# Rework of the third layer's third group, its weight split, and its output sum (pool, vector, scalar and tensor engines)

A Trainium2 kernel in raw Bass, reviewed for correctness before it was run.

## The reference

~~~python
import numpy as np
import jax
import jax.numpy as jnp
def _softmax(x, axis=-1):
    return jax.nn.softmax(x, axis=axis)
def _gelu(x):
    return jax.nn.gelu(x, approximate=True)
def _silu(x):
    return jax.nn.silu(x)
def _sigmoid(x):
    return jax.nn.sigmoid(x)
def _layernorm(x, axis=-1, eps=1e-05):
    m = jnp.mean(x, axis=axis, keepdims=True)
    v = jnp.var(x, axis=axis, keepdims=True)
    return (x - m) / jnp.sqrt(v + eps)
def _scatter_add(tgt, idx, src, axis=0):
    return tgt.at[idx].add(src)
def _segment_sum(src, seg, n):
    return jax.ops.segment_sum(src, seg, n)
kernel_name = 'mk_rec_standalone_d1_rec_r8_745814'
def setup_inputs(seed: int=0):
    np.random.seed(seed)
    _w = jnp.asarray
    def _rec_inputs():
        import jax
        import jax.numpy as jnp
        _rk = jax.random.key(seed)
        r_x0 = -0.000292821 + 1.00034 * jax.random.normal(jax.random.fold_in(_rk, 1), (512, 32, 64), jnp.float32)
        return r_x0
    r_x0 = _rec_inputs()
    def _L0_rec_setup():
        import jax, jax.numpy as jnp
        import numpy as np
        B, M, D = (256, 32, 64)
        SIZES = (128, 128, 128)
        def _cin(x0, Ws, bs):
            h = x0
            outs = []
            n = len(Ws)
            for i in range(n):
                H = h.shape[1]
                Wk = Ws[i].reshape(Ws[i].shape[0], H, M)
                xk = jax.nn.relu(jnp.einsum('bhd,bmd,ohm->bod', h, x0, Wk) + bs[i][None, :, None])
                if i != n - 1:
                    half = xk.shape[1] // 2
                    outs.append(xk[:, :half])
                    h = xk[:, half:]
                else:
                    outs.append(xk)
            return jnp.concatenate([o.sum(axis=-1) for o in outs], axis=1)
        key = jax.random.key(seed)
        ks = jax.random.split(key, 7)
        x0 = jax.random.normal(ks[0], (B, M, D), dtype=jnp.float32)
        inp = {'x0': x0}
        prev = M
        for i, s in enumerate(SIZES):
            inp[f'W{i + 1}'] = jax.random.normal(ks[1 + 2 * i], (s, prev * M), dtype=jnp.float32) * 0.05
            inp[f'b{i + 1}'] = jnp.zeros((s,), dtype=jnp.float32)
            prev = s // 2 if i != len(SIZES) - 1 else s
        return inp
    _L0_rec_all = _L0_rec_setup()
    _L0_rec_in = {k: v for k, v in _L0_rec_all.items() if k in ('W1', 'b1', 'W2', 'b2', 'W3', 'b3')}
    del _L0_rec_all
    return {'r_x0': r_x0, 'L0_rec_W1': _L0_rec_in['W1'], 'L0_rec_b1': _L0_rec_in['b1'], 'L0_rec_W2': _L0_rec_in['W2'], 'L0_rec_b2': _L0_rec_in['b2'], 'L0_rec_W3': _L0_rec_in['W3'], 'L0_rec_b3': _L0_rec_in['b3']}
def reference(r_x0, L0_rec_W1, L0_rec_b1, L0_rec_W2, L0_rec_b2, L0_rec_W3, L0_rec_b3):
    import jax
    import jax.numpy as jnp
    def _L0_rec_ref(x0, W1, b1, W2, b2, W3, b3):
        import jax, jax.numpy as jnp
        import numpy as np
        B, M, D = (256, 32, 64)
        SIZES = (128, 128, 128)
        def _cin(x0, Ws, bs):
            h = x0
            outs = []
            n = len(Ws)
            for i in range(n):
                H = h.shape[1]
                Wk = Ws[i].reshape(Ws[i].shape[0], H, M)
                xk = jax.nn.relu(jnp.einsum('bhd,bmd,ohm->bod', h, x0, Wk) + bs[i][None, :, None])
                if i != n - 1:
                    half = xk.shape[1] // 2
                    outs.append(xk[:, :half])
                    h = xk[:, half:]
                else:
                    outs.append(xk)
            return jnp.concatenate([o.sum(axis=-1) for o in outs], axis=1)
        return _cin(x0, (W1, W2, W3), (b1, b2, b3))
    y = _L0_rec_ref(r_x0, L0_rec_W1, L0_rec_b1, L0_rec_W2, L0_rec_b2, L0_rec_W3, L0_rec_b3)
    return y
_drawn_inputs = setup_inputs
def setup_inputs(seed=0):
    import zlib
    import numpy as np
    out = dict(_drawn_inputs(seed))
    spreads = {'L0_rec_b1': (0.0, 0.34), 'L0_rec_b2': (0.0, 0.398), 'L0_rec_b3': (0.0, 0.358)}
    factors = {}
    for name, (base, spread) in spreads.items():
        noise = np.random.default_rng([zlib.crc32(name.encode()), seed]).standard_normal(out[name].shape)
        drawn = base * np.exp(spread * noise) if base else spread * noise
        out[name] = jnp.asarray(drawn.astype(out[name].dtype))
    for name, factor in factors.items():
        out[name] = (out[name] * factor).astype(out[name].dtype)
    return out
~~~

## The kernel before

This version passed the check below.

~~~python
import concourse.bass as bass
from concourse import mybir
from contextlib import ExitStack
import numpy as np
B, M, D = 512, 32, 64
HID, OUT = 64, 128
TOK = B * D
T = 512
BT = T // D
TILES = TOK // T
BLK = 32
NB = 128 // BLK
XC = M // NB
G = 4
ROWS = 128 + XC
Q = 4
MIXED = 2
PARTS = {1: 2, 2: 1}
HEADS = 2
WARM = 3, 2
HEAD = G + 1
FIRST = 2
XSLOTS, PSLOTS, HSLOTS, LSLOTS = 4, 4, 4, 3
BANKS = 2
BLOCKS = B // 128
def x_rows():
    n = np.arange(ROWS)
    return (n % BLK + XC * (n // BLK)) % M
def shift_rows():
    p = np.arange(128)[:, None]
    return p % BLK, x_rows()[p + np.arange(XC)[None, :]]
def live(t):
    return 0 <= t < TILES
def kind(i, layer, q):
    if layer == 0:
        return "plain" if i < HEADS else "pool"
    return ("vector", "pool", "mixed" if PARTS[layer] else "plain", "pool")[q]
def parts(i, layer, q):
    k = kind(i, layer, q)
    return slice(G, G) if k == "plain" else slice(G - PARTS[layer], G) if k == "mixed" else slice(0, G)
def chunk_order(layer):
    whole = [G * MIXED + c for c in range(G - PARTS[layer])]
    return [c for c in range(G * Q) if c not in whole] + whole
ORDER = {layer: chunk_order(layer) for layer in (1, 2)}
NP = {layer: G * (Q - 1) + PARTS[layer] for layer in (1, 2)}
def spread_by_act(t):
    return t == 0
GROUPS = [(i, layer, q) for i in range(TILES + 2) for layer in range(3) if live(i - layer)
          for q in range(Q if layer else 1)]
def numbered(*kinds):
    return {g: n for n, g in enumerate(g for g in GROUPS if kind(*g) in kinds)}
POOL_NO, VECTOR_NO, PLAIN_NO = numbered("pool", "mixed"), numbered("vector"), numbered("plain", "mixed")
SPLIT_NO, SLOT_NO = numbered("pool", "vector", "mixed"), numbered("pool", "plain", "mixed")
SPLITS, SLOTTED = list(SPLIT_NO), list(SLOT_NO)
LAYER_NO = {u: n for n, u in enumerate((i, layer) for i in range(TILES + 2) for layer in range(3) if live(i - layer))}
LAYERS = list(LAYER_NO)
USE_NO = {u: n for n, u in enumerate((i, layer, lay) for i in range(TILES + 2) for layer in range(3) if live(i - layer)
                                     for lay in range(2 if layer else 1))}
USES = list(USE_NO)
def cin_kernel(nc, xrows, xdup, w1, w1t, w2, w3, bias, ident_in, out):
    f32, f32r = mybir.dt.float32, mybir.dt.float32r
    ALU, ACT, AX = mybir.AluOpType, mybir.ActivationFunctionType, mybir.AxisListType
    ctx = ExitStack()
    with ctx:
        def sb(name, shape, dt=f32):
            return ctx.enter_context(nc.sbuf_tensor(name, shape, dt))
        def ps(name, shape):
            return ctx.enter_context(nc.psum_tensor(name, shape, f32))
        def sem(name):
            return ctx.enter_context(nc.semaphore(name))
        W5 = sb("W5", [128, OUT])
        W1H, W1L = sb("W1H", [128, G, OUT], f32r), sb("W1L", [128, G, OUT], f32r)
        WF = {n: sb(f"WF{n}", [128, G * Q - NP[n], OUT]) for n in (1, 2)}
        WH = {n: sb(f"WH{n}", [128, NP[n], OUT], f32r) for n in (1, 2)}
        WL = {n: sb(f"WL{n}", [128, NP[n], OUT], f32r) for n in (1, 2)}
        bias_sb = sb("bias_sb", [128, 3])
        ident = sb("ident", [128, 128])
        X = sb("X", [128, XSLOTS, XC, T])
        XD = sb("XD", [128, T])
        H = [sb("H2", [128, 2, T]), sb("H3", [128, 2, T])]
        ZN = sb("ZN", [128, T])
        ZS = sb("ZS", [128, PSLOTS, G, T])
        ZH = sb("ZH", [128, HSLOTS, G, T], f32r)
        ZL = sb("ZL", [128, LSLOTS, G, T], f32r)
        R12 = sb("R12", [128, T])
        R3 = sb("R3", [128, T])
        S12 = sb("S12", [128, B + BT])
        S3 = sb("S3", [128, B])
        W1 = X[:, 2, 0, :].rearrange("p (g o) -> p g o", g=G)
        W1T = X[:, 2, 1, :].rearrange("p (g o) -> p g o", g=G)
        staged = X[:, 3, :, :].rearrange("p j (g o) -> p (j g) o", g=G)
        WS = {1: staged[:, 0:NP[1], :], 2: staged[:, NP[1]:NP[1] + NP[2], :]}
        OUTS = X[:, 0, 0:2, :].rearrange("p a (b c) -> p (a b) c", b=2)
        ACC = [ps(f"ACC{n}", [128, T]) for n in range(BANKS)]
        HP = [ps(f"HP{n}", [128, T]) for n in range(BANKS)]
        ZP = ps("ZP", [128, G, T])
        TR = [ZP[:, n, :] for n in range(BLOCKS)]
        w1_loaded, w5_loaded = sem("w1_loaded"), sem("w5_loaded")
        ws_loaded = [sem("ws_loaded2"), sem("ws_loaded3")]
        wf_loaded = [sem("wf_loaded2"), sem("wf_loaded3")]
        bias_loaded, ident_loaded = sem("bias_loaded"), sem("ident_loaded")
        w1_summed, w1_high, w1_low = sem("w1_summed"), sem("w1_high"), sem("w1_low")
        w_high, w_low = sem("w_high"), sem("w_low")
        cleared, blank = sem("cleared"), sem("blank")
        x_rest, first_ready = sem("x_rest"), sem("first_ready")
        x_head = [sem(f"x_head{n}") for n in range(HEADS)]
        x_loaded = [sem(f"x_loaded{n}") for n in range(XSLOTS)]
        xd_loaded = sem("xd_loaded")
        lay1_loaded = [sem("lay1_loaded2"), sem("lay1_loaded3")]
        operand_copied = sem("operand_copied")
        narrow_ready, narrow_used = sem("narrow_ready"), sem("narrow_used")
        product_ready, vector_ready = sem("product_ready"), sem("vector_ready")
        plain_used = sem("plain_used")
        high_ready, high_used = sem("high_ready"), sem("high_used")
        low_by_pool, low_by_dve, low_used = sem("low_by_pool"), sem("low_by_dve"), sem("low_used")
        direct_done = [sem("direct_done2"), sem("direct_done3")]
        hidden_done = [sem("hidden_done2"), sem("hidden_done3")]
        relu_done = [sem(f"relu_done{n}") for n in range(3)]
        sums12, sums3 = sem("sums12"), sem("sums3")
        tr_done, tr12_done = sem("tr_done"), sem("tr12_done")
        outs_ready, out12_ready, stored = sem("outs_ready"), sem("out12_ready"), sem("stored")
        block = ctx.enter_context(nc.Block())
        def wait_low(engine, g):
            if kind(*g) == "vector":
                engine.wait_ge(low_by_dve, VECTOR_NO[g] + 1)
            else:
                engine.wait_ge(low_by_pool, POOL_NO[g] + 1)
        def wait_relu(engine, i, layer):
            engine.wait_ge(relu_done[layer], i - layer + 1)
        def spread_hidden(engine, t, layer):
            engine.wait_ge(hidden_done[layer], t + 1)
            lay0, lay1 = H[layer][:, 0, :], H[layer][:, 1, :]
            src = HID if layer == 0 else 0
            rows = lay0[src:src + HID, :]
            engine.dma_start(lay1[BLK:BLK + HID, :], rows).then_inc(lay1_loaded[layer], 16)
            engine.dma_start(lay1[0:BLK, :], rows[BLK:HID, :]).then_inc(lay1_loaded[layer], 16)
            engine.dma_start(lay1[128 - BLK:128, :], rows[0:BLK, :]).then_inc(lay1_loaded[layer], 16)
        @block.sync
        def _(sp):
            def load_x(t):
                src = bass.AP(xrows.tensor, t * ROWS * T, [[T, 128], [1, XC * T]])
                to = X[:, t % XSLOTS, :, :].rearrange("p j t -> p (j t)")
                sp.dma_start(to, src).then_inc(x_loaded[t % XSLOTS], 16)
            def load_x_part(t, first, end, landed):
                src = bass.AP(xrows.tensor, (t * ROWS + first) * T, [[T, 128], [1, (end - first) * T]])
                to = X[:, t, first:end, :].rearrange("p j t -> p (j t)")
                sp.dma_start(to, src).then_inc(landed, 16)
            def load_xd(t):
                if t >= 1:
                    sp.wait_ge(operand_copied, USE_NO[t - 1, 0, 0] + 1)
                sp.dma_start(XD[:, :], xdup[t, :, :]).then_inc(xd_loaded, 16)
            def load_weights(w, wd):
                n = NP[w + 1]
                sp.dma_start(WS[w + 1], wd[:, 0:n, :]).then_inc(ws_loaded[w], 16)
                sp.dma_start(WF[w + 1][:, :, :], wd[:, n:G * Q, :]).then_inc(wf_loaded[w], 16)
            load_xd(0)
            load_x_part(0, 0, FIRST, x_head[0])
            sp.dma_start(W1, w1[:, 0:G, :]).then_inc(w1_loaded, 16)
            sp.dma_start(W1T, w1t).then_inc(w1_loaded, 16)
            load_x_part(0, FIRST, HEAD, x_rest)
            sp.dma_start(W5[:, :], w1[:, G, :]).then_inc(w5_loaded, 16)
            sp.dma_start(bias_sb[:, :], bias).then_inc(bias_loaded, 16)
            load_xd(1)
            load_x_part(1, 0, HEAD, x_head[1])
            load_weights(0, w2)
            load_x_part(0, HEAD, XC, x_loaded[0])
            load_x_part(1, HEAD, XC, x_loaded[1])
            load_weights(1, w3)
            sp.dma_start(ident[:, :], ident_in).then_inc(ident_loaded, 16)
            for i in range(TILES + 2):
                t = i + 1
                if live(t) and t >= HEADS:
                    load_xd(t)
                    if t == 2:
                        sp.wait_ge(w1_low, 1)
                        sp.wait_ge(plain_used, HEADS)
                    if t == 3:
                        sp.wait_ge(w_low, 2)
                    if t >= XSLOTS:
                        sp.wait_ge(product_ready, SLOT_NO[t - XSLOTS + 2, 2, Q - 1] + 1)
                    load_x(t)
                if live(i) and not spread_by_act(i):
                    spread_hidden(sp, i, 0)
                if live(i - 1) and not spread_by_act(i - 1):
                    spread_hidden(sp, i - 1, 1)
            for n in range(BLOCKS - 1):
                sp.wait_ge(outs_ready, n + 1)
                sp.dma_start(out[128 * n:128 * n + 128, :], OUTS[:, n, :]).then_inc(stored, 16)
            last = BLOCKS - 1
            sp.wait_ge(out12_ready, 1)
            sp.dma_start(out[128 * last:B, 0:OUT], OUTS[:, last, 0:OUT]).then_inc(stored, 16)
            sp.wait_ge(outs_ready, BLOCKS)
            sp.dma_start(out[128 * last:B, OUT:2 * OUT], OUTS[:, last, OUT:2 * OUT]).then_inc(stored, 16)
            sp.wait_ge(stored, 16 * (BLOCKS + 1))
        @block.vector
        def _(dve):
            nc.vector.memset(S12[HID:2 * HID, 0:BT], 0.0).then_inc(cleared, 1)
            nc.vector.memset(S12[0:HID, B:B + BT], 0.0).then_inc(cleared, 1)
            def sum_w1():
                dve.wait_ge(w1_loaded, 32)
                w = W1[:, 1:G, :]
                nc.vector.tensor_tensor(w, w, W1T[:, 1:G, :], ALU.add).then_inc(w1_summed, 1)
            def low_w1():
                dve.wait_ge(w1_high, 1)
                nc.vector.tensor_tensor(W1L[:, :, :], W1, W1H[:, :, :], ALU.subtract).then_inc(w1_low, 1)
            def low_weights(w):
                dve.wait_ge(w_high, w + 1)
                nc.vector.tensor_tensor(WL[w + 1][:, :, :], WS[w + 1], WH[w + 1][:, :, :], ALU.subtract).then_inc(w_low, 1)
            def h_over(u, chunks):
                bank = HP[u % BANKS][:, :]
                p, c = bank.ap
                return bass.AP(bank.tensor, bank.offset, [list(p), [0, chunks], list(c)])
            def product(i, layer, q):
                g = i, layer, q
                t, u = i - layer, USE_NO[i, layer, q // 2]
                dve.wait_ge(operand_copied, u + 1)
                if layer == 0:
                    if i < HEADS:
                        dve.wait_ge(x_head[i], 16)
                    else:
                        dve.wait_ge(x_loaded[i % XSLOTS], 16 * (i // XSLOTS + 1))
                if layer == 1 and q == 1 and t < HEADS:
                    dve.wait_ge(x_loaded[t], 16)
                h = h_over(u, G)
                x = X[:, t % XSLOTS, G * (q % 2):G * (q % 2) + G, :]
                if kind(*g) == "vector":
                    if VECTOR_NO[g] >= 1:
                        dve.wait_ge(low_by_dve, VECTOR_NO[g])
                    nc.vector.tensor_tensor(ZP[:, :, :], h, x, ALU.mult).then_inc(vector_ready, 1)
                    return
                m = SLOT_NO[g]
                if g == (0, 0, 0):
                    c = slice(0, FIRST)
                    nc.vector.tensor_tensor(ZS[:, m, c, :], h_over(u, FIRST), x[:, c, :], ALU.mult).then_inc(first_ready, 1)
                    sum_w1()
                    dve.wait_ge(x_rest, 16)
                    c = slice(FIRST, G)
                    nc.vector.tensor_tensor(ZS[:, m, c, :], h_over(u, G - FIRST), x[:, c, :],
                                            ALU.mult).then_inc(product_ready, 1)
                    return
                if m >= PSLOTS:
                    before = SLOTTED[m - PSLOTS]
                    if kind(*before) != "pool":
                        dve.wait_ge(plain_used, PLAIN_NO[before] + 1)
                    if kind(*before) != "plain":
                        dve.wait_ge(low_by_pool, POOL_NO[before] + 1)
                nc.vector.tensor_tensor(ZS[:, m % PSLOTS, :, :], h, x, ALU.mult).then_inc(product_ready, 1)
            def narrow(i):
                u = USE_NO[i, 0, 0]
                if i >= 1:
                    dve.wait_ge(narrow_used, i)
                nc.vector.tensor_tensor(ZN[:, :], HP[u % BANKS][:, :], X[:, i % XSLOTS, G, :],
                                        ALU.mult).then_inc(narrow_ready, 1)
            def low(i, layer, q):
                n = SPLIT_NO[i, layer, q]
                if n >= LSLOTS:
                    dve.wait_ge(low_used, n - LSLOTS + 1)
                dve.wait_ge(high_ready, n + 1)
                nc.vector.tensor_tensor(ZL[:, n % LSLOTS, :, :], ZP[:, :, :], ZH[:, n % HSLOTS, :, :],
                                        ALU.subtract).then_inc(low_by_dve, 1)
            def sum12(i):
                lo, hi = (0 if live(i) else HID), (2 * HID if live(i - 1) else HID)
                if live(i):
                    dve.wait_ge(relu_done[0], i + 1)
                if live(i - 1):
                    dve.wait_ge(relu_done[1], i)
                nc.vector.reduce_sum(S12[lo:hi, BT * i:BT * i + BT],
                                     R12[lo:hi, :].rearrange("p (b d) -> p b d", d=D), AX.X).then_inc(sums12, 1)
            def sum3(t):
                dve.wait_ge(relu_done[2], t + 1)
                nc.vector.reduce_sum(S3[:, BT * t:BT * t + BT],
                                     R3[:, :].rearrange("p (b d) -> p b d", d=D), AX.X).then_inc(sums3, 1)
            def gather12(n):
                if n < BLOCKS - 1:
                    dve.wait_ge(tr_done, n + 1)
                else:
                    dve.wait_ge(tr12_done, BLOCKS)
                tr, o = TR[n], OUTS[:, n, :]
                nc.vector.tensor_copy(o[:, 0:HID], tr[:, 0:HID])
                last = nc.vector.tensor_copy(o[:, HID:2 * HID], tr[:, OUT + HID:2 * OUT])
                if n == BLOCKS - 1:
                    last.then_inc(out12_ready, 1)
            def gather3(n):
                dve.wait_ge(tr_done, n + 1)
                nc.vector.tensor_copy(OUTS[:, n, OUT:2 * OUT], TR[n][:, 2 * OUT:3 * OUT]).then_inc(outs_ready, 1)
            for i in range(TILES + 3):
                if live(i):
                    product(i, 0, 0)
                    narrow(i)
                if i == 2:
                    low_weights(1)
                if live(i - 1):
                    product(i, 1, 0)
                    if i == 1:
                        low_weights(0)
                        sum12(0)
                        low_w1()
                    product(i, 1, 1)
                    if i == 1:
                        low(i, 1, 0)
                    product(i, 1, 2)
                if 1 <= i - 1 <= TILES:
                    sum12(i - 1)
                if live(i - 1):
                    if i > 1:
                        low(i, 1, 0)
                    product(i, 1, 3)
                if live(i - 2):
                    product(i, 2, 0)
                    product(i, 2, 1)
                    if i == TILES + 1:
                        low(i, 2, 0)
                    product(i, 2, 2)
                    if live(i - 3):
                        sum3(i - 3)
                    if i <= TILES:
                        low(i, 2, 0)
                    product(i, 2, 3)
            for n in range(BLOCKS - 1):
                gather12(n)
                gather3(n)
            gather12(BLOCKS - 1)
            sum3(TILES - 1)
            gather3(BLOCKS - 1)
        @block.gpsimd
        def _(pool):
            nc.gpsimd.memset(R3[:, :], 0.0).then_inc(blank, 1)
            for g in POOL_NO:
                n, m = SPLIT_NO[g], SLOT_NO[g]
                if n >= LSLOTS:
                    pool.wait_ge(low_used, n - LSLOTS + 1)
                pool.wait_ge(high_ready, n + 1)
                c = parts(*g)
                nc.gpsimd.tensor_tensor(ZL[:, n % LSLOTS, c, :], ZS[:, m % PSLOTS, c, :], ZH[:, n % HSLOTS, c, :],
                                        ALU.subtract).then_inc(low_by_pool, 1)
        @block.scalar
        def _(act):
            def wait_use(u):
                i, layer, lay = USES[u]
                if layer == 0:
                    act.wait_ge(narrow_ready, i + 1)
                else:
                    act.wait_ge(product_ready, SLOT_NO[i, layer, 2 * lay + 1] + 1)
            def copy_operand(i, layer, lay):
                u, t = USE_NO[i, layer, lay], i - layer
                if layer == 0:
                    act.wait_ge(xd_loaded, 16 * (t + 1))
                    src = XD[:, :]
                else:
                    if lay == 0:
                        act.wait_ge(direct_done[layer - 1], t + 1)
                    else:
                        act.wait_ge(lay1_loaded[layer - 1], 48 * (t + 1))
                    src = H[layer - 1][:, lay, :]
                if u >= BANKS:
                    wait_use(u - BANKS)
                nc.scalar.activation(HP[u % BANKS][:, :], src, ACT.Copy).then_inc(operand_copied, 1)
            def high(i, layer, q):
                g = i, layer, q
                if kind(*g) == "plain":
                    return
                n = SPLIT_NO[g]
                if n >= HSLOTS:
                    act.wait_ge(high_used, n - HSLOTS + 1)
                    wait_low(act, SPLITS[n - HSLOTS])
                c = parts(*g)
                if kind(*g) == "vector":
                    act.wait_ge(vector_ready, VECTOR_NO[g] + 1)
                    src = ZP[:, c, :]
                else:
                    act.wait_ge(product_ready, SLOT_NO[g] + 1)
                    src = ZS[:, SLOT_NO[g] % PSLOTS, c, :]
                nc.scalar.activation(ZH[:, n % HSLOTS, c, :], src, ACT.Copy).then_inc(high_ready, 1)
            def relu(t, layer):
                acc = ACC[LAYER_NO[t + layer, layer] % BANKS]
                if layer == 0 and t < HEADS:
                    act.wait_ge(narrow_used, t + 1)
                else:
                    act.wait_ge(low_used, SPLIT_NO[t + layer, layer, Q - 1 if layer else 0] + 1)
                b = bias_sb[:, layer:layer + 1]
                if layer == 2:
                    if t >= 1:
                        act.wait_ge(sums3, t)
                    nc.scalar.activation(R3[:, :], acc[:, :], ACT.Relu, bias=b).then_inc(relu_done[2], 1)
                    return
                hid, rest = (slice(HID, 2 * HID), slice(0, HID))[::1 if layer == 0 else -1]
                if t >= 1:
                    act.wait_ge(operand_copied, USE_NO[t + layer, layer + 1, 1] + 1)
                nc.scalar.activation(H[layer][hid, 0, :], acc[hid, :], ACT.Relu,
                                     bias=b[hid, :]).then_inc(hidden_done[layer], 1)
                nc.scalar.activation(H[layer][rest, 0, :], acc[hid, :], ACT.Relu,
                                     bias=b[hid, :]).then_inc(direct_done[layer], 1)
                if (t, layer) == (0, 0):
                    copy_operand(1, 1, 0)
                if spread_by_act(t):
                    spread_hidden(act, t, layer)
                if t + layer >= 1:
                    act.wait_ge(sums12, t + layer)
                nc.scalar.activation(R12[rest, :], acc[rest, :], ACT.Relu,
                                     bias=b[rest, :]).then_inc(relu_done[layer], 1)
            def high_w1():
                act.wait_ge(w1_summed, 1)
                nc.scalar.activation(W1H[:, :, :], W1, ACT.Copy).then_inc(w1_high, 1)
            def high_weights(w):
                act.wait_ge(ws_loaded[w], 16)
                nc.scalar.activation(WH[w + 1][:, :, :], WS[w + 1], ACT.Copy).then_inc(w_high, 1)
            copy_operand(0, 0, 0)
            for i in range(TILES + 2):
                if i == 1:
                    high(1, 1, 0)
                if live(i - 1):
                    copy_operand(i, 1, 1)
                if live(i):
                    high(i, 0, 0)
                if live(i - 1) and i >= 2:
                    high(i, 1, 0)
                if live(i - 2):
                    relu(i - 2, 1)
                if i == 1:
                    relu(1, 0)
                    copy_operand(2, 0, 0)
                if live(i - 2):
                    copy_operand(i, 2, 0)
                if live(i - 1):
                    high(i, 1, 1)
                if i == TILES + 1:
                    copy_operand(i, 2, 1)
                    high(i, 2, 0)
                if live(i - 3):
                    relu(i - 3, 2)
                if live(i - 1):
                    high(i, 1, 2)
                if live(i - 2) and i <= TILES:
                    copy_operand(i, 2, 1)
                if live(i - 1):
                    high(i, 1, 3)
                if i == 0:
                    high_w1()
                    act.wait_ge(bias_loaded, 16)
                    copy_operand(1, 0, 0)
                if live(i) and i != 1:
                    relu(i, 0)
                if live(i - 2) and i <= TILES:
                    high(i, 2, 0)
                if live(i + 1) and i >= 2:
                    copy_operand(i + 1, 0, 0)
                if live(i - 2):
                    high(i, 2, 1)
                if live(i) and i >= 1:
                    copy_operand(i + 1, 1, 0)
                if i < 2:
                    high_weights(i)
                if live(i - 2):
                    high(i, 2, 2)
                    high(i, 2, 3)
            relu(TILES - 1, 2)
        @block.tensor
        def _(pe):
            def wait_bank(i, layer):
                n = LAYER_NO[i, layer]
                if n >= BANKS:
                    wait_relu(pe, *LAYERS[n - BANKS])
                return ACC[n % BANKS][:, :]
            def plain(g, acc, w, chunks, first):
                m = SLOT_NO[g]
                if g == (0, 0, 0):
                    pe.wait_ge(first_ready, 1)
                else:
                    pe.wait_ge(product_ready, m + 1)
                for n, c in enumerate(chunks):
                    if g == (0, 0, 0) and c == FIRST:
                        pe.wait_ge(product_ready, m + 1)
                    last = nc.tensor.matmul(acc, w[:, n, :], ZS[:, m % PSLOTS, c, :], start=(first and n == 0), stop=False)
                last.then_inc(plain_used, 1)
            def split_high(g, acc, wh, wl, first):
                n, chunks = SPLIT_NO[g], range(G)[parts(*g)]
                pe.wait_ge(high_ready, n + 1)
                for k, c in enumerate(chunks):
                    nc.tensor.matmul(acc, wl[:, k, :], ZH[:, n % HSLOTS, c, :], start=(first and k == 0), stop=False)
                for k, c in enumerate(chunks):
                    last = nc.tensor.matmul(acc, wh[:, k, :], ZH[:, n % HSLOTS, c, :], start=False, stop=False)
                last.then_inc(high_used, 1)
            def split_low(g, acc, wh, end):
                n, chunks = SPLIT_NO[g], range(G)[parts(*g)]
                wait_low(pe, g)
                for k, c in enumerate(chunks):
                    last = nc.tensor.matmul(acc, wh[:, k, :], ZL[:, n % LSLOTS, c, :],
                                            start=False, stop=(end and k == len(chunks) - 1))
                last.then_inc(low_used, 1)
            def narrow(i, acc, end):
                pe.wait_ge(narrow_ready, i + 1)
                nc.tensor.matmul(acc, W5[:, :], ZN[:, :], start=False, stop=end).then_inc(narrow_used, 1)
            def layer1(i):
                g, acc = (i, 0, 0), wait_bank(i, 0)
                if i == 0:
                    pe.wait_ge(w1_summed, 1)
                    pe.wait_ge(w5_loaded, 16)
                if i == HEADS:
                    pe.wait_ge(w1_low, 1)
                if kind(*g) == "plain":
                    plain(g, acc, W1, range(G), True)
                    narrow(i, acc, True)
                else:
                    split_high(g, acc, W1H, W1L, True)
                    narrow(i, acc, False)
                    split_low(g, acc, W1H, True)
            def group(i, layer, q, acc):
                g = i, layer, q
                if kind(*g) in ("plain", "mixed"):
                    plain(g, acc, WF[layer], range(parts(*g).start), False)
                if kind(*g) != "plain":
                    k = ORDER[layer].index(G * q + parts(*g).start)
                    wh, wl = WH[layer][:, k:k + G, :], WL[layer][:, k:k + G, :]
                    split_high(g, acc, wh, wl, q == 0)
                    split_low(g, acc, wh, q == Q - 1)
            def turn12(n):
                a = 128 * n
                nc.tensor.transpose(TR[n][:, 0:OUT], S12[:, a:a + 128], ident[:, :])
                nc.tensor.transpose(TR[n][:, OUT:2 * OUT], S12[:, a + BT:a + BT + 128],
                                    ident[:, :]).then_inc(tr12_done, 1)
            def turn3(n):
                a = 128 * n
                nc.tensor.transpose(TR[n][:, 2 * OUT:3 * OUT], S3[:, a:a + 128], ident[:, :]).then_inc(tr_done, 1)
            def keep_warm(acc, count):
                for _ in range(count):
                    nc.tensor.matmul(acc, R3[:, 0:OUT], R3[:, :], start=True, stop=True)
            pe.wait_ge(blank, 1)
            keep_warm(ACC[0][:, :], WARM[0])
            for i in range(TILES + 2):
                if live(i):
                    layer1(i)
                for layer in (1, 2):
                    if not live(i - layer):
                        continue
                    acc = wait_bank(i, layer)
                    if i == 1:
                        keep_warm(acc, WARM[1])
                    if i == layer:
                        pe.wait_ge(wf_loaded[layer - 1], 16)
                        pe.wait_ge(w_low, layer)
                    for q in range(Q):
                        if i == TILES + 1 and q == Q - 1:
                            pe.wait_ge(cleared, 2)
                            pe.wait_ge(ident_loaded, 16)
                            pe.wait_ge(sums12, TILES + 1)
                            pe.wait_ge(sums3, 128 * (BLOCKS - 1) // BT)
                            for n in range(BLOCKS - 1):
                                turn12(n)
                                turn3(n)
                            turn12(BLOCKS - 1)
                        group(i, layer, q, acc)
            pe.wait_ge(sums3, TILES)
            turn3(BLOCKS - 1)
def kernel(**inputs):
    import concourse.bacc as bacc
    from concourse.bass_utils import run_bass_kernel_spmd
    f = {k: np.asarray(v) for k, v in inputs.items()}
    hrow, xrow = shift_rows()
    x = f["r_x0"].reshape(TILES, BT, M, D).transpose(0, 2, 1, 3).reshape(TILES, M, T)
    xdup = np.concatenate([x] * NB, axis=1)
    w = f["L0_rec_W1"].reshape(OUT, M, M)
    w1 = w[:, hrow, xrow[:, :G + 1]].transpose(1, 2, 0)
    w1t = w[:, xrow[:, :G], hrow].transpose(1, 2, 0)
    upper_first = np.r_[HID:OUT, 0:HID]
    def arranged(w, order, chunks):
        w = w.reshape(OUT, HID, M)[order]
        half = (np.arange(128) // BLK)[:, None] % 2
        lays = [w[:, BLK * ((half + lay) % 2) + hrow, xrow] for lay in (0, 1)]
        return np.concatenate(lays, axis=2).transpose(1, 2, 0)[:, chunks]
    arrays = {
        "xrows": x[:, x_rows()], "xdup": xdup, "w1": w1, "w1t": w1t,
        "w2": arranged(f["L0_rec_W2"], upper_first, ORDER[1]),
        "w3": arranged(f["L0_rec_W3"], np.arange(OUT), ORDER[2]),
        "bias": np.stack([f["L0_rec_b1"], f["L0_rec_b2"][upper_first], f["L0_rec_b3"]], axis=1),
        "ident": np.eye(128, dtype=x.dtype),
    }
    arrays = {"in_" + k: np.ascontiguousarray(v) for k, v in arrays.items()}
    nc = bacc.Bacc("TRN2", target_bir_lowering=False, num_devices=1)
    args = [nc.dram_tensor(k, v.shape, mybir.dt.from_np(v.dtype), kind="ExternalInput").ap() for k, v in arrays.items()]
    args.append(nc.dram_tensor("out", (B, 2 * OUT), mybir.dt.float32, kind="ExternalOutput").ap())
    cin_kernel(nc, *args)
    return run_bass_kernel_spmd(nc, [arrays], core_ids=[0]).results[0]["out"]
~~~

## The change

The change takes work off GpSimd and VectorE in the third layer. Group q=2 becomes a "half" group: two chunks go to plain fp32 matmuls through ZS, and two are split into high and low parts through the PSUM buffer ZP, with VectorE doing the subtraction. The layer's sum over D moves from a VectorE `reduce_sum` to ScalarE, which runs eight Relu activations in place in the accumulator bank and writes each sum to a column of S3 through `accum_out`. R3 and `sums3` go away, and a constant BLANK tile feeds the warm-up matmuls.

~~~diff
--- before.py
+++ after.py
@@ -14,9 +14,9 @@
 G = 4
 ROWS = 128 + XC
 Q = 4
 MIXED = 2
-PARTS = {1: 2, 2: 1}
+PARTS = {1: 2, 2: 2}
 HEADS = 2
 WARM = 3, 2
 HEAD = G + 1
 FIRST = 2
@@ -33,12 +33,12 @@
     return 0 <= t < TILES
 def kind(i, layer, q):
     if layer == 0:
         return "plain" if i < HEADS else "pool"
-    return ("vector", "pool", "mixed" if PARTS[layer] else "plain", "pool")[q]
+    return ("vector", "pool", "mixed" if layer == 1 else "half", "pool")[q]
 def parts(i, layer, q):
     k = kind(i, layer, q)
-    return slice(G, G) if k == "plain" else slice(G - PARTS[layer], G) if k == "mixed" else slice(0, G)
+    return slice(G, G) if k == "plain" else slice(G - PARTS[layer], G) if k in ("mixed", "half") else slice(0, G)
 def chunk_order(layer):
     whole = [G * MIXED + c for c in range(G - PARTS[layer])]
     return [c for c in range(G * Q) if c not in whole] + whole
 ORDER = {layer: chunk_order(layer) for layer in (1, 2)}
@@ -48,10 +48,10 @@
 GROUPS = [(i, layer, q) for i in range(TILES + 2) for layer in range(3) if live(i - layer)
           for q in range(Q if layer else 1)]
 def numbered(*kinds):
     return {g: n for n, g in enumerate(g for g in GROUPS if kind(*g) in kinds)}
-POOL_NO, VECTOR_NO, PLAIN_NO = numbered("pool", "mixed"), numbered("vector"), numbered("plain", "mixed")
-SPLIT_NO, SLOT_NO = numbered("pool", "vector", "mixed"), numbered("pool", "plain", "mixed")
+POOL_NO, VECTOR_NO, PLAIN_NO = numbered("pool", "mixed"), numbered("vector", "half"), numbered("plain", "mixed", "half")
+SPLIT_NO, SLOT_NO = numbered("pool", "vector", "mixed", "half"), numbered("pool", "plain", "mixed", "half")
 SPLITS, SLOTTED = list(SPLIT_NO), list(SLOT_NO)
 LAYER_NO = {u: n for n, u in enumerate((i, layer) for i in range(TILES + 2) for layer in range(3) if live(i - layer))}
 LAYERS = list(LAYER_NO)
 USE_NO = {u: n for n, u in enumerate((i, layer, lay) for i in range(TILES + 2) for layer in range(3) if live(i - layer)
@@ -82,9 +82,9 @@
         ZS = sb("ZS", [128, PSLOTS, G, T])
         ZH = sb("ZH", [128, HSLOTS, G, T], f32r)
         ZL = sb("ZL", [128, LSLOTS, G, T], f32r)
         R12 = sb("R12", [128, T])
-        R3 = sb("R3", [128, T])
+        BLANK = sb("BLANK", [128, T])
         S12 = sb("S12", [128, B + BT])
         S3 = sb("S3", [128, B])
         W1 = X[:, 2, 0, :].rearrange("p (g o) -> p g o", g=G)
         W1T = X[:, 2, 1, :].rearrange("p (g o) -> p g o", g=G)
@@ -115,14 +115,14 @@
         low_by_pool, low_by_dve, low_used = sem("low_by_pool"), sem("low_by_dve"), sem("low_used")
         direct_done = [sem("direct_done2"), sem("direct_done3")]
         hidden_done = [sem("hidden_done2"), sem("hidden_done3")]
         relu_done = [sem(f"relu_done{n}") for n in range(3)]
-        sums12, sums3 = sem("sums12"), sem("sums3")
+        sums12 = sem("sums12")
         tr_done, tr12_done = sem("tr_done"), sem("tr12_done")
         outs_ready, out12_ready, stored = sem("outs_ready"), sem("out12_ready"), sem("stored")
         block = ctx.enter_context(nc.Block())
         def wait_low(engine, g):
-            if kind(*g) == "vector":
+            if kind(*g) in ("vector", "half"):
                 engine.wait_ge(low_by_dve, VECTOR_NO[g] + 1)
             else:
                 engine.wait_ge(low_by_pool, POOL_NO[g] + 1)
         def wait_relu(engine, i, layer):
@@ -241,10 +241,18 @@
                 if m >= PSLOTS:
                     before = SLOTTED[m - PSLOTS]
                     if kind(*before) != "pool":
                         dve.wait_ge(plain_used, PLAIN_NO[before] + 1)
-                    if kind(*before) != "plain":
+                    if kind(*before) in ("pool", "mixed"):
                         dve.wait_ge(low_by_pool, POOL_NO[before] + 1)
+                if kind(*g) == "half":
+                    whole, halved = slice(0, parts(*g).start), parts(*g)
+                    nc.vector.tensor_tensor(ZS[:, m % PSLOTS, whole, :], h_over(u, G - PARTS[layer]), x[:, whole, :],
+                                            ALU.mult).then_inc(product_ready, 1)
+                    dve.wait_ge(low_by_dve, VECTOR_NO[g])
+                    nc.vector.tensor_tensor(ZP[:, halved, :], h_over(u, PARTS[layer]), x[:, halved, :],
+                                            ALU.mult).then_inc(vector_ready, 1)
+                    return
                 nc.vector.tensor_tensor(ZS[:, m % PSLOTS, :, :], h, x, ALU.mult).then_inc(product_ready, 1)
             def narrow(i):
                 u = USE_NO[i, 0, 0]
                 if i >= 1:
@@ -255,9 +263,10 @@
                 n = SPLIT_NO[i, layer, q]
                 if n >= LSLOTS:
                     dve.wait_ge(low_used, n - LSLOTS + 1)
                 dve.wait_ge(high_ready, n + 1)
-                nc.vector.tensor_tensor(ZL[:, n % LSLOTS, :, :], ZP[:, :, :], ZH[:, n % HSLOTS, :, :],
+                c = parts(i, layer, q)
+                nc.vector.tensor_tensor(ZL[:, n % LSLOTS, c, :], ZP[:, c, :], ZH[:, n % HSLOTS, c, :],
                                         ALU.subtract).then_inc(low_by_dve, 1)
             def sum12(i):
                 lo, hi = (0 if live(i) else HID), (2 * HID if live(i - 1) else HID)
                 if live(i):
@@ -265,12 +274,8 @@
                 if live(i - 1):
                     dve.wait_ge(relu_done[1], i)
                 nc.vector.reduce_sum(S12[lo:hi, BT * i:BT * i + BT],
                                      R12[lo:hi, :].rearrange("p (b d) -> p b d", d=D), AX.X).then_inc(sums12, 1)
-            def sum3(t):
-                dve.wait_ge(relu_done[2], t + 1)
-                nc.vector.reduce_sum(S3[:, BT * t:BT * t + BT],
-                                     R3[:, :].rearrange("p (b d) -> p b d", d=D), AX.X).then_inc(sums3, 1)
             def gather12(n):
                 if n < BLOCKS - 1:
                     dve.wait_ge(tr_done, n + 1)
                 else:
@@ -286,8 +291,10 @@
             for i in range(TILES + 3):
                 if live(i):
                     product(i, 0, 0)
                     narrow(i)
+                if live(i - 3) and i <= TILES + 1:
+                    low(i - 1, 2, 2)
                 if i == 2:
                     low_weights(1)
                 if live(i - 1):
                     product(i, 1, 0)
@@ -307,25 +314,21 @@
                     product(i, 1, 3)
                 if live(i - 2):
                     product(i, 2, 0)
                     product(i, 2, 1)
+                    low(i, 2, 0)
+                    product(i, 2, 2)
+                    product(i, 2, 3)
                     if i == TILES + 1:
-                        low(i, 2, 0)
-                    product(i, 2, 2)
-                    if live(i - 3):
-                        sum3(i - 3)
-                    if i <= TILES:
-                        low(i, 2, 0)
-                    product(i, 2, 3)
+                        low(i, 2, 2)
             for n in range(BLOCKS - 1):
                 gather12(n)
                 gather3(n)
             gather12(BLOCKS - 1)
-            sum3(TILES - 1)
             gather3(BLOCKS - 1)
         @block.gpsimd
         def _(pool):
-            nc.gpsimd.memset(R3[:, :], 0.0).then_inc(blank, 1)
+            nc.gpsimd.memset(BLANK[:, :], 0.0).then_inc(blank, 1)
             for g in POOL_NO:
                 n, m = SPLIT_NO[g], SLOT_NO[g]
                 if n >= LSLOTS:
                     pool.wait_ge(low_used, n - LSLOTS + 1)
@@ -363,9 +366,9 @@
                 if n >= HSLOTS:
                     act.wait_ge(high_used, n - HSLOTS + 1)
                     wait_low(act, SPLITS[n - HSLOTS])
                 c = parts(*g)
-                if kind(*g) == "vector":
+                if kind(*g) in ("vector", "half"):
                     act.wait_ge(vector_ready, VECTOR_NO[g] + 1)
                     src = ZP[:, c, :]
                 else:
                     act.wait_ge(product_ready, SLOT_NO[g] + 1)
@@ -378,11 +381,13 @@
                 else:
                     act.wait_ge(low_used, SPLIT_NO[t + layer, layer, Q - 1 if layer else 0] + 1)
                 b = bias_sb[:, layer:layer + 1]
                 if layer == 2:
-                    if t >= 1:
-                        act.wait_ge(sums3, t)
-                    nc.scalar.activation(R3[:, :], acc[:, :], ACT.Relu, bias=b).then_inc(relu_done[2], 1)
+                    for n in range(BT):
+                        d = slice(D * n, D * n + D)
+                        last = nc.scalar.activation(acc[:, d], acc[:, d], ACT.Relu, bias=b,
+                                                    accum_out=S3[:, BT * t + n:BT * t + n + 1])
+                    last.then_inc(relu_done[2], 1)
                     return
                 hid, rest = (slice(HID, 2 * HID), slice(0, HID))[::1 if layer == 0 else -1]
                 if t >= 1:
                     act.wait_ge(operand_copied, USE_NO[t + layer, layer + 1, 1] + 1)
@@ -505,9 +510,9 @@
                     narrow(i, acc, False)
                     split_low(g, acc, W1H, True)
             def group(i, layer, q, acc):
                 g = i, layer, q
-                if kind(*g) in ("plain", "mixed"):
+                if kind(*g) in ("plain", "mixed", "half"):
                     plain(g, acc, WF[layer], range(parts(*g).start), False)
                 if kind(*g) != "plain":
                     k = ORDER[layer].index(G * q + parts(*g).start)
                     wh, wl = WH[layer][:, k:k + G, :], WL[layer][:, k:k + G, :]
@@ -522,9 +527,9 @@
                 a = 128 * n
                 nc.tensor.transpose(TR[n][:, 2 * OUT:3 * OUT], S3[:, a:a + 128], ident[:, :]).then_inc(tr_done, 1)
             def keep_warm(acc, count):
                 for _ in range(count):
-                    nc.tensor.matmul(acc, R3[:, 0:OUT], R3[:, :], start=True, stop=True)
+                    nc.tensor.matmul(acc, BLANK[:, 0:OUT], BLANK[:, :], start=True, stop=True)
             pe.wait_ge(blank, 1)
             keep_warm(ACC[0][:, :], WARM[0])
             for i in range(TILES + 2):
                 if live(i):
@@ -542,15 +547,16 @@
                         if i == TILES + 1 and q == Q - 1:
                             pe.wait_ge(cleared, 2)
                             pe.wait_ge(ident_loaded, 16)
                             pe.wait_ge(sums12, TILES + 1)
-                            pe.wait_ge(sums3, 128 * (BLOCKS - 1) // BT)
+                            pe.wait_ge(relu_done[2], 128 * (BLOCKS - 1) // BT)
                             for n in range(BLOCKS - 1):
                                 turn12(n)
                                 turn3(n)
                             turn12(BLOCKS - 1)
                         group(i, layer, q, acc)
-            pe.wait_ge(sums3, TILES)
+            pe.wait_ge(relu_done[2], TILES)
+            pe.wait_ge(out12_ready, 1)
             turn3(BLOCKS - 1)
 def kernel(**inputs):
     import concourse.bacc as bacc
     from concourse.bass_utils import run_bass_kernel_spmd
~~~

## The check

The check is the build for the chip, then a run in the instruction-level simulator with its race detector on. The run must end, and the outputs must be finite and agree with the reference within bounds. The ways it can end:

A. it passes
B. a data race: two accesses to the same memory (SBUF, PSUM or DRAM) that nothing orders, a PSUM bank conflict among them
C. a semaphore race: a wait that different increments can meet, or an increment or clear that is not ordered with a wait and can change what the wait sees
D. deadlock or hang: instructions wait on each other for ever, whether the build finds the cycle, the simulator stops, or the run times out
E. NaN or inf turns up in an output or on the way
F. wrong values: finite, but they differ from the reference by more than the check allows
G. a read of memory that was never written or still holds another tile's data, or an access out of bounds
H. the build refuses the kernel: no space, an operand or instruction that the hardware rules do not allow, or a check of the builder such as low-precision accumulation
I. the chip stops the program with an error

## The review, before the run

**ZP, now used three times per trip.** The writers are product(i,1,0), product(i,2,0) and the half of product(i,2,2). The readers are ACT `high` and DVE `low`.
- VECTOR_NO runs (i,1,0), (i,2,0), (i,2,2), (i+1,1,0). DVE issues its lows in that order, because `low(i - 1, 2, 2)` precedes product(i,1,0).
- The half waits `low_by_dve >= VECTOR_NO[g]`, so low(i,2,0) has finished. `low` itself waits `high_ready`, so ACT has left ZP.
- Deferred lows cover i-1 = 2..64, and (65,2,2) runs at the end of trip 65. Each group gets exactly one.

**Tail transposes into ZP.** TR is ZP banks 0..3. PE reaches the turns only after `split_low` of (65,2,2), which waits for `low_by_dve`. By then DVE and ACT have both finished with ZP.
- turn3(3) writes bank 3, which gather12(3) reads. The old order came through sum3; the new `pe.wait_ge(out12_ready, 1)` replaces it.
- The waits before that point are met: tr_done reaches 3, tr12_done reaches 4, and sums12 counts 65.

**ZS slots.** There are seven per steady trip and PSLOTS=4.
- A slot after a half waits only `plain_used`. That suffices, because only PE reads its chunks 0:2 and nothing reads chunks 2:4.
- The old contents of 2:4 were released when the half itself waited on group m-4.
- product_ready still rises once per slotted group, in SLOT_NO order.

**ZH and ZL.** Nine splits per steady trip. `wait_low` and `high` both treat "half" as a VectorE group. PE reads chunks 2 and 3 through `range(G)[parts(*g)]`, so the unwritten half of a slot is never read.

**Deadlock.**
- ACT runs copy(i+1,1,0) before high(i,2,2), and that copy waits for product(i,2,3). DVE reaches that product without needing high(i,2,2).
- low(i,2,0) needs low_used of (i,1,1). PE's bank wait for (i,1) needs relu(i-3,2), which ACT runs before high(i,1,2).
- low(i-1,2,2) needs low_used of (i-1,1,3) and high(i-1,2,2), both from the previous trip. product(i,0,0) and narrow(i) ahead of it need nothing later.
- In trip 65, relu(62,2) needs PE to finish (64,2,3), hence low(64,2,2). That is DVE's first work in the trip.

**ACC and S3.** relu(t,2) waits for the last low_used of the layer, then reads and writes disjoint 64-column slices.
- Only the last activation increments `relu_done[2]`. ScalarE is strictly in order, and gather12 before gather3 already relies on the same property of VectorE.
- The next user of the bank is PE two layers later, behind `wait_relu`. It begins with start=True, so ScalarE's values are overwritten.
- S3 column `BT * t + n` matches slice n, giving 512 columns written once each. `relu_done[2] >= 48` covers columns 0..383 for turn3(0..2), and 64 covers the rest.
- `accum_out` is written rather than added to memory, so S3 needs no clearing. An fp32 PSUM write by ScalarE is legal.

**HP and X.** The operand bank is released on product(i,2,3), which follows both half products on DVE. `load_x` waits on the same product.

**Weights.** NP[2]=14. ORDER[2] is 0..7, 10..15, 8, 9. Chunk 10 is at index 8 and chunk 12 at index 10, ending at 14. WF holds chunks 8 and 9. Staging uses 28 of 32 blocks in X slot 3, still guarded by `w_low >= 2` before x(3) loads.

**Space.** The tensors add up to about 212,050 bytes per partition against the about 208 KiB that the Trainium skill's SBUF page leaves after the DMA scratch. The change adds 512 bytes, leaving under 1 KiB. PSUM is unchanged at eight banks.

**Numerics.** Two split chunks use the high/low scheme already used in layer 1. Sixty-four fp32 additions per output are harmless.

The least trusted place is the in-place Relu with `accum_out`, where one increment stands for eight PSUM writes and eight S3 writes. SBUF space comes next.

Chances: A 86%, B 5%, C 1%, D 2%, E 1%, F 2%, G 1%, H 2%, I 0%.

Forecast: A

## The result

The version passed the check.

## An earlier try

An earlier version of this change failed with a data race:

~~~text
PsumBankConflict: PSUM bank conflict (core 0): PE WRITE(ZP) and the earlier DVE READ(ZP) both use PSUM bank 7, partitions 0-31, and nothing orders them: the earlier instruction is DVE instruction #979 and engine PE is only synchronized with DVE instructions through #968. Two engines may not access one 2048-byte PSUM bank within the same 32-partition quadrant at the same time, reads included and whether or not their bytes overlap (here partitions 0-127 on DVE and 0-127 on PE): the bank is one single-ported RAM per partition and the hardware does not arbitrate. On trn2 the NEFF runs to completion and NRT reports TRAINIUM_NC_ERROR_TYPE_PSUM_COLLISION (NRT_EXEC_COMPLETED_WITH_ERR, code 1004), a colliding read can return corrupted data and a colliding Activation or DVE write is mostly dropped; measured for every pairing of a PE write, an Activation read or write and a DVE read or write in one block, clean across quadrants and across banks. Order the two with a semaphore wait, or put them on different banks. (neuron-cc's scheduler fences such pairs, in a pass concourse does not run; Tile serializes the accesses to each PSUM bank.)
[cut]
~~~

From that version to this one:

~~~diff
--- before.py
+++ after.py
@@ -555,6 +555,7 @@
                             turn12(BLOCKS - 1)
                         group(i, layer, q, acc)
             pe.wait_ge(relu_done[2], TILES)
+            pe.wait_ge(out12_ready, 1)
             turn3(BLOCKS - 1)
 def kernel(**inputs):
     import concourse.bacc as bacc
~~~

## Why

**The last transpose into ZP decides this case.** TR[3] is `ZP[:, 3, :]`. If PSUM is handed out in declaration order (two ACC, two HP, four ZP), that is bank 7.

`turn3(BLOCKS - 1)` writes columns 256 to 383 of it on PE. `gather12(BLOCKS - 1)` reads columns 0:64 and 192:256 of it on DVE. No bytes overlap, but the bank is shared.

Before the change, DVE ran `gather12(BLOCKS - 1)`, then `sum3(TILES - 1)`, and PE waited for `sums3`. That counter also said the gather was over.

After the change PE waits for `relu_done[2]`, which ScalarE raises. That activation depends on PE's `low_used`, so the chain runs PE, ScalarE, PE and never passes the gather. The earlier try had exactly this.

The instruction numbers agree. DVE's compute instructions up to low(65,2,2) are:
- 2 memsets, 66 for the layer-0 products with `sum_w1`, 64 narrow, and 3 weight lows;
- 256 products and 64 lows in layer 1, and 65 `sum12`;
- 320 products, 64 low(i,2,0) and 64 low(i,2,2) in layer 2.

That makes 968. PE's last tie to DVE is `low_by_dve` for that low. Nine copies for blocks 0 to 2 reach #977, so `gather12(3)` is #978 and #979. The tool names #968 and #979.

`pe.wait_ge(out12_ready, 1)` closes the gap. `out12_ready` is raised on #979, the second copy. It closes no circle: `gather12(3)` itself waits only for `tr12_done`, the gathers before it wait for `tr_done` up to 3, and PE's code raises both before this wait. SP also waits for the value 1, and nothing clears it.

**ZP between products.** Each product into ZP waits for all earlier DVE lows that read ZP, as in `dve.wait_ge(low_by_dve, VECTOR_NO[g])`. Each low waits for `high_ready`, so ScalarE has left the banks too.

The deferred `low(i - 1, 2, 2)` stands before product(i,1,0), which waits for it. Moved below that product, DVE would wait for its own later instruction and hang (not run).

**ZS release.** A half group's ZS chunks 0:2 are read only by PE's plain matmuls. Nothing reads its chunks 2:4, whose old contents were released when the half waited for the slot's previous user, so `plain_used` is enough to free the slot. The test `if kind(*before) in ("pool", "mixed"):` keeps a half from being looked up in POOL_NO. With the old test, `POOL_NO[before]` would be a missing key and the build would stop (not run).

**Sum in the accumulator.** Eight activations cover disjoint 64-column slices and eight S3 columns, and `last.then_inc(relu_done[2], 1)` counts one per tile. PE's 48 covers columns 0 to 383 and its 64 covers all 512. S3 is never cleared, so an `accum_out` that added to memory would have met unwritten bytes. The pass shows that the simulator stores the sum.

**Weights.** Chunks 10 and 11 sit at places 8 and 9 of WH[2]; chunks 8 and 9 are in WF[2]. The host order and `NP` both derive from `PARTS`, so they moved together.

**Not settled.** One failing run and one passing run isolate only the `out12_ready` wait. Every other point rests on the code and the pass. No timing was shown.

## On a chip

A simulator pass leaves open whether one increment on the eighth activation covers the seven earlier accumulator writes to S3, and whether the accumulator starts afresh for each activation; no chip run is shown. The Trainium skill's VectorE page says a ScalarE accumulator output used as the next operation's `scale` is read stale when no semaphore stands between, which is a reason to test this on silicon, though the reader here is another engine behind a semaphore.

## The review in hindsight

The forecast was right, and the deciding step was taken: "turn3(3) writes bank 3, which gather12(3) reads. The old order came through sum3; the new `pe.wait_ge(out12_ready, 1)` replaces it." The earlier try differs by that one line and failed on that pair of accesses.

The step worked because the review named an order that the removed `sums3` had carried besides its own data, and the wait that replaces it.

The tail transpose was rightly treated as closed. The in-place Relu was named as least trusted, and it is the point that a simulator pass still leaves open on a chip. The review did not spell out why `relu_done[2]` alone would fail: ScalarE never waits for the gather.

One claim was stated with thin support: "`accum_out` is written rather than added to memory". The code does not say it, the pages say that the results are added into the engine's accumulator but not what becomes of the old bytes in memory, and the run bears it out in the simulator.

## What to carry to other kernels

When a step moves to another engine and its semaphore goes away, list everything the old semaphore ordered, including earlier instructions of the old engine that merely stood before it. A counter from the new engine tells of that engine's own work and of what it has waited for, so check each item of the list against that.

Check PSUM pairs by bank, not by columns: the Trainium skill's PSUM page says two engines on one bank and quadrant at the same time collide even at disjoint columns. If the tool gives instruction numbers, count the engine's instructions to find which access is left unordered.
